# A change to a kernel

A Trainium2 kernel in Tile for eight cores. Each change is traced through the code before it is run; then its result is given, and at the end why.

## The kernel

This version passes the check below. Lines that stand in the diff are not repeated here, as marked.

~~~python
# ... lines 1 to 3 stand in the diff
from concourse import mybir
DT = mybir.dt
# ... lines 6 to 14 stand in the diff
def input_shard_spec():
    return {"adj": (("core_a", "core_b", "hbm"), None)}
def kernel(tc, ins, outs):
    nc = tc.nc
# ... lines 19 to 383 stand in the diff
~~~

## The check

Each version is built for the chip and then run in the instruction-level simulator with its race detector on. The run must end, and the outputs must be finite and agree with the reference within bounds. A version can fail by a data race, a semaphore race, a deadlock, NaN or inf, wrong values, a read of memory that it has not written, or a refusal by the build. The simulator fills memory that was never written with NaN and refuses most reads of bytes that still belong to an earlier tile. Tile gives a tile its slot at its first write; tiles of one tag take their slots in the order in which the code first writes them, while other ready work may be reordered; a deadlock over slots is found when the kernel is built. The race detector takes semaphore waits and drains, with what follows from them, as order. Queue order serves between TensorE's matmuls and transposes, except in the row-tile case below; on another engine it does not order a compute instruction's write after an earlier compute instruction's read, whatever the distance. It also counts as data races, when nothing orders them, two engines on one PSUM bank and 32-partition quadrant, reads included; two matmuls from different row tiles of one tiling mode into one bank and quadrant; and two Pool instructions in which different Q7 cores both read or both write the same 16 partitions, the cores being counted from each operand's start partition. A wait on an engine's compute instruction covers its earlier compute instructions. Most reads of SBUF or PSUM bytes last written under another tensor's name are refused, padding included.

## Change 1, to the kernel above

~~~diff
--- before.py
+++ after.py
@@ -1,3 +1,4 @@
+import ml_dtypes
 import numpy as np
 import concourse.bass as bass
 import concourse.tile as tile
@@ -6,9 +7,7 @@
 ALU = mybir.AluOpType
 AF = mybir.ActivationFunctionType
 AX = mybir.AxisListType
-N = 4096
-D = 64
-R = 8
+ET = mybir.EngineType
 NB = 8
 CUT = 100.0
 EPS = 1e-5
@@ -19,365 +18,462 @@
     bf, f32, i16 = DT.bfloat16, DT.float32, DT.int16
     x, adj = ins["x"], ins["adj"]
     out = outs[0]
+    pe = nc.tensor
     eye = np.eye(128, dtype=np.float32)
     tri = np.zeros((128, 128), dtype=np.float32)
     for p in range(128):
         tri[p, :p] = -128.0
     cen = np.kron(np.eye(2), np.eye(64) - 1.0 / 64.0).astype(np.float32)
-    consts_np = np.concatenate([eye, tri, np.full((128, 128), -128.0, np.float32), cen, -128.0 * eye], axis=1)
+    consts_np = np.concatenate(
+        [eye, tri, np.full((128, 128), -128.0, np.float32), -128.0 * eye, cen], axis=1
+    ).astype(ml_dtypes.bfloat16)
     consts_d = nc.inline_tensor(consts_np, name="consts_np")
-    with tc.sbuf_pool(name="big", bufs=1) as big, tc.sbuf_pool(name="work", bufs=2) as work:
+    with (
+        tc.sbuf_pool(name="big", bufs=1) as big,
+        tc.sbuf_pool(name="l0", bufs=3) as l0,
+        tc.sbuf_pool(name="lw", bufs=2) as lw,
+        tc.psum_pool(name="ps", bufs=1) as psp,
+    ):
+        banks = [psp.tile([128, 512], f32, name=f"bank{i}") for i in range(8)]
         consts = big.tile([128, 640], bf, name="consts")
-        nc.gpsimd.dma_start(out=consts[:], in_=consts_d[:])
+        nc.scalar.dma_start(out=consts[:], in_=consts_d[:])
         ident = consts[:, 0:128]
         triw = consts[:, 128:256]
         onesw = consts[:, 256:384]
-        cenw = consts[:, 384:512]
-        m128 = consts[:, 512:640]
+        m128 = consts[:, 384:512]
+        cenw = consts[:, 512:640]
         xall = big.tile([128, NB, 256], bf, name="xall")
         adjr = [big.tile([128, 4, 512], bf, name=f"adjr{a}") for a in range(NB)]
         adjv = adj[:, :].rearrange("(p q) c -> p q c", q=4)
+        sync_order = tc.manual_schedule(engines={ET.SP})
+        sync_order.__enter__()
         for a in reversed(range(NB)):
             nc.sync.dma_start(out=adjr[a][:], in_=adjv[:, :, 512 * a : 512 * a + 512])
-        nc.scalar.dma_start(out=xall[:], in_=x[:, :].rearrange("(a p t) f -> p a (t f)", a=NB, p=128))
+            if a == NB - 2:
+                nc.sync.dma_start(out=xall[:], in_=x[:, :].rearrange("(a p t) f -> p a (t f)", a=NB, p=128))
         xown = big.tile([128, 4, 64], bf, name="xown")
         pid = nc.gpsimd.partition_id()
         nc.gpsimd.dma_start(
             out=xown[:], in_=x[bass.ds(pid * 512, 512), :].rearrange("(p t) f -> p t f", t=4)
         )
-        ones_row = big.tile([2, 256], bf, name="ones_row")
-        nc.vector.memset(ones_row[:], 1.0)
+        zt = big.tile([128, 512], bf, name="zt")
+        nc.vector.memset(zt[:], 0.0)
         ones64 = big.tile([128, 64], bf, name="ones64")
         nc.vector.memset(ones64[:], 1.0)
+        ones2 = big.tile([2, 128], bf, name="ones2")
+        nc.vector.memset(ones2[:], 1.0)
         epst = big.tile([128, 1], f32, name="epst")
         nc.vector.memset(epst[:], EPS)
-        gath = [big.tile([128, NB, 256], bf, name=f"gath{k}") for k in range(5)]
+        gath = [[big.tile([128, NB, 128], bf, name=f"gath{k}{c}") for c in range(2)] for k in range(5)]
         adjT = [big.tile([128, 4, 512], bf, name=f"adjT{a}") for a in range(NB)]
-        def bd_tile(name):
-            t = big.tile([128, 128], bf, name=name)
+        def bd_load(name, n, src):
+            t = big.tile([128, n, 128], bf, name=name)
             nc.gpsimd.memset(t[:], 0.0)
-            return t
-        def bd_fill(t, src, bias=None):
             for h in range(2):
                 s = slice(64 * h, 64 * h + 64)
-                if bias is None:
-                    nc.vector.tensor_copy(t[s, s], src[s, :])
+                nc.sync.dma_start(out=t[s, :, s], in_=src)
+            return t
+        one = lambda w: w[:, :].unsqueeze(1)
+        w0 = bd_load("w0", 1, one(ins["L0_gnn_weight"]))
+        b0 = big.tile([128, 1], bf, name="b0")
+        for h in range(2):
+            nc.sync.dma_start(
+                out=b0[64 * h : 64 * h + 64, :], in_=ins["L0_gnn_bias"][:].rearrange("(f o) -> f o", o=1)
+            )
+        gru_in = []
+        for k in (1, 2):
+            wd = bd_load(f"W{k}", 1, one(ins[f"L1_gnn_W{k}"]))
+            wih = bd_load(f"wih{k}", 3, ins[f"L1_gnn_wih{k}"][:, :].rearrange("(g o) f -> o g f", g=3))
+            whh = bd_load(f"whh{k}", 3, ins[f"L1_gnn_whh{k}"][:, :].rearrange("(g o) f -> o g f", g=3))
+            bt = big.tile([2, 4, 2, 64], bf, name=f"bt{k}")
+            nc.gpsimd.memset(bt[:], 0.0)
+            bi = ins[f"L1_gnn_bih{k}"][:].rearrange("(o g f) -> o g f", o=1, g=3)
+            bh = ins[f"L1_gnn_bhh{k}"][:].rearrange("(o g f) -> o g f", o=1, g=3)
+            for h in range(2):
+                nc.sync.dma_start(out=bt[0:1, 0:3, h, :], in_=bi)
+                nc.sync.dma_start(out=bt[1:2, 0:2, h, :], in_=bh[:, 0:2, :])
+                nc.sync.dma_start(out=bt[1:2, 3, h, :], in_=bh[:, 2, :])
+            gru_in.append((wd, wih, whh, bt))
+        w2 = bd_load("w2", 1, one(ins["L2_gnn_W"]))
+        w3 = bd_load("w3", 2, ins["L3_gnn_W"][:, :].rearrange("o (s f) -> o s f", s=2))
+        sync_order.__exit__(None, None, None)
+        def bview(i, n):
+            return banks[i][:].bitcast(bf)[:, 0:n]
+        def mm(o, lhsT, rhs, start, stop):
+            pe.matmul(o, lhsT=lhsT, rhs=rhs, start=start, stop=stop, skip_group_check=True)
+        w02T = big.tile([128, 256], bf, name="w02T")
+        w02c = big.tile([128, 256], bf, name="w02c")
+        w0c, w2c = w02c[:, 0:128], w02c[:, 128:256]
+        w3c = big.tile([128, 2, 128], bf, name="w3c")
+        gru = []
+        prep = []
+        def prep_a():
+            ps = bview(6, 256)
+            pe.transpose(ps[:, 0:128], w0[:, 0, :], ident)
+            pe.transpose(ps[:, 128:256], w2[:, 0, :], ident)
+            nc.vector.tensor_copy(w02T[:], ps)
+        def prep_b():
+            ps = banks[7][:, 0:256]
+            mm(ps[:, 0:128], w02T[:, 0:128], cenw, True, True)
+            mm(ps[:, 128:256], w02T[:, 128:256], cenw, True, True)
+            nc.vector.tensor_copy(w02c[:], ps)
+        def prep_c():
+            ps = banks[6][:, 0:256]
+            mm(ps[:, 0:128], w3[:, 0, :], cenw, True, True)
+            mm(ps[:, 128:256], w3[:, 1, :], cenw, True, True)
+            nc.vector.tensor_tensor(w3c[:, 0, :], ps[:, 0:128], cenw, op=ALU.add)
+            nc.vector.tensor_copy(w3c[:, 1, :], ps[:, 128:256])
+        prep += [prep_a, prep_b, prep_c]
+        for k in range(2):
+            wd, wih, whh, bt = gru_in[k]
+            wihT = big.tile([128, 384], bf, name=f"wihT{k}")
+            wh = big.tile([128, 3, 128], bf, name=f"wh{k}")
+            WT = big.tile([128, 128], bf, name=f"WT{k}")
+            wi = big.tile([128, 3, 128], bf, name=f"wi{k}")
+            gru.append((wi, wh, bt))
+            def p1(wih=wih, wihT=wihT):
+                ps = bview(7, 384)
+                for g in range(3):
+                    pe.transpose(ps[:, 128 * g : 128 * g + 128], wih[:, g, :], ident)
+                nc.vector.tensor_copy(wihT[:], ps)
+            def p2(whh=whh, wh=wh):
+                ps = bview(6, 384)
+                for g in range(3):
+                    pe.transpose(ps[:, 128 * g : 128 * g + 128], whh[:, g, :], ident)
+                nc.scalar.copy(wh[:].rearrange("p g o -> p (g o)"), ps)
+            def p3(wd=wd, WT=WT):
+                ps = bview(7, 128)
+                pe.transpose(ps, wd[:, 0, :], ident)
+                nc.vector.tensor_copy(WT[:], ps)
+            def p4(WT=WT, wihT=wihT, wi=wi):
+                ps = banks[6][:, 0:384]
+                mm(ps, WT[:], wihT[:], True, True)
+                nc.scalar.copy(wi[:].rearrange("p g o -> p (g o)"), ps)
+            prep += [p1, p2, p3, p4]
+        vl0 = l0.tile([128, 512], bf, name="vl")
+        nc.gpsimd.memset(vl0[:], 0.0)
+        nc.gpsimd.memset(vl0[0:1, :], -CUT)
+        vl = {0: vl0}
+        M, S2, V, W, G = {}, {}, {}, {}, {}
+        agg0 = banks[5][:, 0:256]
+        def tr(k, t):
+            a = NB - 1 - k
+            i = (2 * k + t // 2) % 3
+            if t == 0:
+                M[k] = l0.tile([128, 4, 512], bf, name="m")
+                S2[k] = l0.tile([128, 2, 512], bf, name="s2")
+                V[k] = l0.tile([128, 512], bf, name="v")
+                W[k] = l0.tile([128, 4, 512], i16, name="w")
+            pt = bview(i, 1024).rearrange("p (t n) -> p t n", t=2)
+            for q in range(4):
+                o = 256 * (q % 2) + 128 * (q // 2)
+                pe.transpose(pt[:, t % 2, o : o + 128], adjr[a][:, q, t::4], ident)
+            if t % 2 == 1:
+                dst = adjT[a][:, t - 1 : t + 1, :]
+                if t == 3 and (k == 0 or k % 4 == 3):
+                    nc.vector.tensor_copy(dst, pt)
                 else:
-                    nc.vector.tensor_scalar(t[s, s], src[s, :], bias[s, :], None, op0=ALU.add)
-        def center_fill(t, src):
-            ssum = work.tile([128, 1], f32, name="ssum")
-            nc.vector.reduce_sum(ssum[:], src, axis=AX.X)
-            nmean = work.tile([128, 1], f32, name="nmean")
-            nc.vector.tensor_scalar(nmean[:], ssum[:], -1.0 / 64.0, None, op0=ALU.mult)
-            bd_fill(t, src, nmean)
-        wq = nc.gpsimd
-        with tc.psum_pool(name="wps", bufs=1) as wps:
-            w0 = big.tile([128, 64], bf, name="w0")
+                    nc.scalar.copy(dst, pt)
+        def mask(k, tp):
+            a = NB - 1 - k
+            m = M[k]
+            nc.vector.tensor_scalar(
+                m[:, 2 * tp : 2 * tp + 2, :], adjT[a][:, 2 * tp : 2 * tp + 2, :], 0.0, None, op0=ALU.not_equal
+            )
+            nc.vector.tensor_tensor(S2[k][:, tp, :], m[:, 2 * tp, :], m[:, 2 * tp + 1, :], op=ALU.add)
+            if tp == 1:
+                eng = nc.vector if k == 0 else nc.gpsimd
+                eng.tensor_tensor(V[k][:], S2[k][:, 0, :], S2[k][:, 1, :], op=ALU.add)
+                if k < NB - 1:
+                    vl[k + 1] = l0.tile([128, 512], bf, name="vl")
+                    nc.gpsimd.tensor_tensor(vl[k + 1][:], vl[k][:], V[k][:], op=ALU.add)
+        def chain(k, s):
+            t = 3 - s
+            ch = banks[3 + k % 2][:]
+            if s == 0:
+                mm(ch, onesw, vl[k][:], True, False)
+                mm(ch, triw, V[k][:], False, True)
+            else:
+                mm(ch, m128, M[k][:, t + 1, :], False, True)
+            if t != 0:
+                G[k, t] = l0.tile([128, 512], i16, name="g")
+                nc.scalar.activation(G[k, t][:], ch, AF.Relu)
+            else:
+                nc.vector.scalar_tensor_tensor(W[k][:, t, :], ch, 0.0, M[k][:, t, :], op0=ALU.max, op1=ALU.mult)
+        def gate(k, s):
+            t = 3 - s
+            if t != 0:
+                nc.vector.tensor_tensor(
+                    W[k][:, t, :].bitcast(bf), G[k, t][:].bitcast(bf), M[k][:, t, :], op=ALU.mult
+                )
+        def agg(k, s):
+            t, a = 3 - s, NB - 1 - k
             for h in range(2):
-                wq.dma_start(out=w0[64 * h : 64 * h + 64, :], in_=ins["L0_gnn_weight"][:, :])
-            w0c = bd_tile("w0c")
-            center_fill(w0c, w0[:])
-            b0 = big.tile([1, 2, 64], bf, name="b0")
-            for h in range(2):
-                wq.dma_start(out=b0[:, h, :], in_=ins["L0_gnn_bias"][:].unsqueeze(0))
-            b0s = work.tile([1, 1], f32, name="b0s")
-            nc.vector.reduce_sum(b0s[:], b0[:, 0, :], axis=AX.X)
-            b0m = work.tile([1, 1], f32, name="b0m")
-            nc.vector.tensor_scalar(b0m[:], b0s[:], -1.0 / 64.0, None, op0=ALU.mult)
-            b0c = big.tile([1, 128], bf, name="b0c")
-            nc.vector.tensor_scalar(b0c[:], b0[:].rearrange("o h f -> o (h f)"), b0m[:], None, op0=ALU.add)
-            gru = []
-            for k in (1, 2):
-                Wd = big.tile([128, 64], bf, name=f"Wd{k}")
+                mm(
+                    agg0[64 * h : 64 * h + 64, :], xall[:, a, 64 * t : 64 * t + 64],
+                    W[k][:, t, 256 * h : 256 * h + 256].bitcast(bf),
+                    k == 0 and s == 0, k == NB - 1 and s == 3,
+                )
+        order = {ET.PE, ET.Activation, ET.DVE}
+        with tc.manual_schedule(engines=order):
+            for _ in range(5):
+                mm(banks[7][:], zt[:, 0:128], zt[:], True, True)
+            for t in range(4):
+                tr(0, t)
+            mask(0, 0)
+            mask(0, 1)
+            for t in range(4):
+                tr(1, t)
+            mask(1, 0)
+            steps = {}
+            for k in range(NB):
+                for s in range(4):
+                    steps[4 * k + (k % 2) + 2 * s] = (k, s)
+            for u in range(39):
+                if u - 2 in steps:
+                    agg(*steps[u - 2])
+                if u in steps:
+                    chain(*steps[u])
+                if u - 1 in steps:
+                    gate(*steps[u - 1])
+                kk, t = u // 4 + 2, u % 4
+                if kk < NB:
+                    tr(kk, t)
+                if t == 0 and kk - 1 < NB:
+                    mask(kk - 1, 1)
+                if t == 3 and kk < NB:
+                    mask(kk, 0)
+                if u >= 26 and prep:
+                    prep.pop(0)()
+            while prep:
+                prep.pop(0)()
+        PN, TF, GT, AG = (4, 6), (4, 6), (2, 3), (0, 1)
+        DPS = 7
+        cs = [slice(0, 128), slice(128, 256)]
+        with (
+            tc.collective(
+                replica_groups=[list(range(8))], shared_outs=[g[:] for gg in gath for g in gg], sems=10
+            ) as cc,
+            tc.manual_schedule(engines={ET.PE}),
+        ):
+            pairs = [(a, t) for a in range(NB) for t in range(4)]
+            left = list(pairs)
+            def fill(n):
+                for _ in range(n):
+                    if left:
+                        a, t = left.pop(0)
+                        for h in range(2):
+                            mm(
+                                banks[DPS][64 * h : 64 * h + 64, 0:256], ones64[:],
+                                adjT[a][:, t, 256 * h : 256 * h + 256], (a, t) == (0, 0), not left,
+                            )
+                    else:
+                        mm(banks[5][:, 0:256], zt[:, 0:128], zt[:, 0:256], True, True)
+            def pn(c):
+                return banks[PN[c]][:, 0:128]
+            def tf(c, i=0):
+                return banks[TF[c]][:].bitcast(bf)[:, 512 + 128 * i : 640 + 128 * i]
+            def gt(c, i):
+                return banks[GT[c]][:, 128 * i : 128 * i + 128]
+            def ag(c):
+                return banks[AG[c]][:, 0:128]
+            def to_feat(node, c, dst, i=0, eng=None):
+                pe.transpose(tf(c, i), node, ident)
+                nc.scalar.copy(dst, tf(c, i))
+            def layer_norm(c, outs_):
+                ss = lw.tile([128, 2], f32, name=f"ss{c}")
                 for h in range(2):
-                    wq.dma_start(out=Wd[64 * h : 64 * h + 64, :], in_=ins[f"L1_gnn_W{k}"][:, :])
-                wT = {}
-                for nm in ("wih", "whh"):
-                    wd = big.tile([64, 3, 2, 64], bf, name=f"{nm}d{k}")
-                    for h in range(2):
-                        wq.dma_start(
-                            out=wd[:, :, h, :],
-                            in_=ins[f"L1_gnn_{nm}{k}"][:, :].rearrange("(g o) f -> o g f", g=3),
-                        )
-                    ps = wps.tile([128, 3, 64], bf, name="wtp")
-                    for g in range(3):
-                        nc.tensor.transpose(
-                            ps[:, g, :], wd[:, g, :, :].rearrange("o h f -> o (h f)"), ident[0:64, 0:64]
-                        )
-                    sb = big.tile([128, 3, 64], bf, name=f"{nm}T{k}")
-                    nc.vector.tensor_copy(sb[:], ps[:])
-                    wT[nm] = sb
-                psw = wps.tile([64, 128], bf, name="wwp")
-                nc.tensor.transpose(psw[:], Wd[:], ident)
-                WT = big.tile([64, 128], bf, name=f"WT{k}")
-                nc.vector.tensor_copy(WT[:], psw[:])
-                psc = wps.tile([128, 192], f32, name="wcp")
-                nc.tensor.matmul(
-                    psc[:], lhsT=WT[:], rhs=wT["wih"][0:64, :, :].rearrange("k g o -> k (g o)"), start=True, stop=True
-                )
-                wi, wh = [], []
-                for g in range(3):
-                    t = bd_tile(f"wi{k}{g}")
-                    bd_fill(t, psc[:, 64 * g : 64 * g + 64])
-                    wi.append(t)
-                    t = bd_tile(f"wh{k}{g}")
-                    bd_fill(t, wT["whh"][:, g, :])
-                    wh.append(t)
-                brz = big.tile([2, 2, 2, 64], bf, name=f"brz{k}")
-                bin_ = big.tile([1, 2, 64], bf, name=f"bin{k}")
-                bhn = big.tile([1, 2, 64], bf, name=f"bhn{k}")
-                bi, bh = ins[f"L1_gnn_bih{k}"], ins[f"L1_gnn_bhh{k}"]
-                for h in range(2):
-                    wq.dma_start(out=brz[0:1, :, h, :], in_=bi[0:128].rearrange("(o g f) -> o g f", o=1, g=2))
-                    wq.dma_start(out=brz[1:2, :, h, :], in_=bh[0:128].rearrange("(o g f) -> o g f", o=1, g=2))
-                    wq.dma_start(out=bin_[:, h, :], in_=bi[128:192].unsqueeze(0))
-                    wq.dma_start(out=bhn[:, h, :], in_=bh[128:192].unsqueeze(0))
-                gru.append((wi, wh, brz, bin_, bhn))
-            w2 = big.tile([128, 64], bf, name="w2")
-            for h in range(2):
-                wq.dma_start(out=w2[64 * h : 64 * h + 64, :], in_=ins["L2_gnn_W"][:, :])
-            w2c = bd_tile("w2c")
-            center_fill(w2c, w2[:])
-            w3 = big.tile([64, 2, 2, 64], bf, name="w3")
-            for h in range(2):
-                wq.dma_start(out=w3[:, :, h, :], in_=ins["L3_gnn_W"][:, :].rearrange("o (s f) -> o s f", s=2))
-            w3c = []
-            for s in range(2):
-                ps = wps.tile([128, 64], bf, name="w3p")
-                nc.tensor.transpose(ps[:], w3[:, s, :, :].rearrange("o h f -> o (h f)"), ident[0:64, 0:64])
-                t = bd_tile(f"w3c{s}")
-                center_fill(t, ps[:])
-                w3c.append(t)
-        with (
-            tc.psum_pool(name="ptp", bufs=2) as ptp,
-            tc.psum_pool(name="pch", bufs=3) as pch,
-            tc.psum_pool(name="pag", bufs=1) as pag,
-            tc.sbuf_pool(name="l0", bufs=3) as l0,
-        ):
-            vl = l0.tile([128, 512], bf, name="vl")
-            nc.vector.memset(vl[:], 0.0)
-            nc.vector.memset(vl[0:1, :], -CUT)
-            agg0 = pag.tile([128, 256], f32, name="agg0")
-            for a in reversed(range(NB)):
-                for tp in range(2):
-                    pt = ptp.tile([128, 2, 512], bf, name="pt")
-                    for t in range(2):
-                        for q in range(4):
-                            nc.tensor.transpose(
-                                pt[:, t, 256 * (q % 2) + 128 * (q // 2) : 256 * (q % 2) + 128 * (q // 2) + 128], adjr[a][:, q, 2 * tp + t :: 4], ident
-                            )
-                    if tp == 0:
-                        nc.scalar.copy(adjT[a][:, 0:2, :], pt[:])
-                    else:
-                        nc.vector.tensor_copy(adjT[a][:, 2:4, :], pt[:])
-                m = l0.tile([128, 4, 512], bf, name="m")
-                nc.vector.tensor_scalar(m[:], adjT[a][:], 0.0, None, op0=ALU.not_equal)
-                s2 = l0.tile([128, 2, 512], bf, name="s2")
-                nc.vector.tensor_tensor(s2[:], m[:, 0:2, :], m[:, 2:4, :], op=ALU.add)
-                v = l0.tile([128, 512], bf, name="v")
-                nc.vector.tensor_tensor(v[:], s2[:, 0, :], s2[:, 1, :], op=ALU.add)
-                ch = pch.tile([128, 512], f32, name="ch")
-                nc.tensor.matmul(ch[:], lhsT=triw, rhs=v[:], start=True, stop=False, skip_group_check=True)
-                nc.tensor.matmul(ch[:], lhsT=onesw, rhs=vl[:], start=False, stop=True, skip_group_check=True)
-                if a > 0:
-                    vl2 = l0.tile([128, 512], bf, name="vl")
-                    nc.vector.tensor_tensor(vl2[:], vl[:], v[:], op=ALU.add)
-                    vl = vl2
-                w = l0.tile([128, 4, 512], i16, name="w")
-                for t in reversed(range(4)):
-                    if t < 3:
-                        nc.tensor.matmul(
-                            ch[:], lhsT=m128, rhs=m[:, t + 1, :], start=False, stop=True, skip_group_check=True
-                        )
-                    if t % 2 == 1:
-                        g = l0.tile([128, 512], i16, name="g")
-                        nc.scalar.activation(g[:], ch[:], AF.Relu)
-                        nc.vector.tensor_tensor(
-                            w[:, t, :].bitcast(bf), g[:].bitcast(bf), m[:, t, :], op=ALU.mult
-                        )
-                    else:
-                        nc.vector.scalar_tensor_tensor(
-                            w[:, t, :], ch[:], 0.0, m[:, t, :], op0=ALU.max, op1=ALU.mult
-                        )
-                    for h in range(2):
-                        nc.tensor.matmul(
-                            agg0[64 * h : 64 * h + 64, :],
-                            lhsT=xall[:, a, 64 * t : 64 * t + 64],
-                            rhs=w[:, t, 256 * h : 256 * h + 256].bitcast(bf),
-                            start=(a == NB - 1 and t == 3),
-                            stop=(a == 0 and t == 0),
-                            skip_group_check=True,
-                        )
-            agg0s = big.tile([128, 256], bf, name="agg0s")
-            nc.scalar.mul(agg0s[:], agg0[:], float(2.0 ** (127 - CUT)))
-        def permT(t):
-            return t.rearrange("p (c h) f -> p c h f", c=2)
-        with (
-            tc.psum_pool(name="pb", bufs=1) as pb,
-            tc.sbuf_pool(name="lw", bufs=2) as lw,
-            tc.collective(replica_groups=[list(range(8))], shared_outs=[g[:] for g in gath], sems=5) as cc,
-        ):
-            def to_feat(node, name):
-                ps = pb.tile([128, 2, 128], bf, name="tf")
-                for c in range(2):
-                    nc.tensor.transpose(ps[:, c, :], node[:, 2 * c : 2 * c + 2, :].rearrange("p h f -> p (h f)"), ident)
-                sb = big.tile([128, 256], bf, name=name)
-                nc.vector.tensor_copy(sb[:], ps[:].rearrange("k c p -> k (c p)"))
-                return sb
-            def node_mm(ps, terms, rank1=None):
-                for c in range(2):
-                    n = len(terms) + (rank1 is not None)
-                    for i, (ft, wt) in enumerate(terms):
-                        nc.tensor.matmul(
-                            ps[:, c, :], lhsT=ft[:, 128 * c : 128 * c + 128], rhs=wt,
-                            start=(i == 0), stop=(i == n - 1), skip_group_check=True,
-                        )
-                    if rank1 is not None:
-                        nc.tensor.matmul(
-                            ps[:, c, :], lhsT=ones_row[0:1, 0:128], rhs=rank1, start=False, stop=True,
-                            skip_group_check=True,
-                        )
-            def layer_norm(ps, name, extra=None):
-                sq = lw.tile([128, 256], bf, name="sq")
-                nc.scalar.activation(sq[:], ps[:].rearrange("p c k -> p (c k)"), AF.Square)
-                ss = lw.tile([128, 4], f32, name="ss")
-                nc.vector.reduce_sum(ss[:], sq[:].rearrange("p (g f) -> p g f", f=64), axis=AX.X)
-                sd = lw.tile([128, 4], f32, name="sd")
+                    sq = lw.tile([128, 64], bf, name=f"sq{c}{h}")
+                    v = pn(c)[:, 64 * h : 64 * h + 64]
+                    nc.scalar.activation(sq[:], v, AF.Square, accum_out=ss[:, h : h + 1])
+                sd = lw.tile([128, 2], f32, name=f"sd{c}")
                 nc.scalar.activation(sd[:], ss[:], AF.Sqrt, bias=epst[:], scale=1.0 / 64.0)
-                rs = lw.tile([128, 4], f32, name="rs")
+                rs = lw.tile([128, 2], f32, name=f"rs{c}")
                 nc.vector.reciprocal(rs[:], sd[:])
-                res = []
-                psv = ps[:].rearrange("p c (h f) -> p c h f", h=2)
-                for nm, ex in ((name, None),) + (((name + "s", extra),) if extra is not None else ()):
+                pv = pn(c).rearrange("p (h f) -> p h f", h=2)
+                for o, ex in outs_:
                     sc = rs
                     if ex is not None:
-                        sc = lw.tile([128, 4], f32, name="rse")
+                        sc = lw.tile([128, 2], f32, name=f"rse{c}")
                         nc.vector.tensor_tensor(sc[:], rs[:], ex, op=ALU.mult)
-                    o = big.tile([128, 4, 64], bf, name=nm)
-                    scb = sc[:].rearrange("p (c h) -> p c h", c=2).unsqueeze(3).to_broadcast([128, 2, 2, 64])
-                    nc.vector.tensor_tensor(permT(o[:]), psv, scb, op=ALU.mult)
-                    res.append(o)
-                return res
-            def exchange(k, payload):
+                    nc.vector.tensor_tensor(
+                        o.rearrange("p (h f) -> p h f", h=2), pv,
+                        sc[:].unsqueeze(2).to_broadcast([128, 2, 64]), op=ALU.mult,
+                    )
+            def send(k, c, payload):
                 cc.remote_dma_broadcast_einops(
-                    gath[k][:], payload[:].rearrange("p t f -> p (t f)"), remote_sem=cc.sems[k],
-                    repeat="R p f -> S p R f",
+                    gath[k][c][:], payload, remote_sem=cc.sems[2 * k + c], repeat="R p f -> S p R f"
                 )
-                cc.wait_inc(cc.sems[k], 16, acquire=[gath[k][:]])
-            def spmm(lhs, name="agg", post=None):
-                ps = pb.tile([128, 256], f32, name="agg")
+            def recv(k):
+                for c in range(2):
+                    cc.wait_inc(cc.sems[2 * k + c], 16, acquire=[gath[k][c][:]])
+            def spmm(k, p, c, start, stop):
                 for a in range(NB):
-                    for t in range(4):
+                    for t in range(2):
                         for h in range(2):
-                            nc.tensor.matmul(
-                                ps[64 * h : 64 * h + 64, :], lhsT=lhs(a, t),
-                                rhs=adjT[a][:, t, 256 * h : 256 * h + 256],
-                                start=(a == 0 and t == 0),
-                                stop=(a == NB - 1 and t == 3 and post is None),
-                                skip_group_check=True,
+                            mm(
+                                ag(c)[64 * h : 64 * h + 64, :], gath[k][p][:, a, 64 * t : 64 * t + 64],
+                                adjT[a][:, 2 * p + t, 256 * h + 128 * c : 256 * h + 128 * c + 128],
+                                start and (a, t) == (0, 0), stop and (a, t) == (NB - 1, 1),
                             )
-                if post is not None:
-                    nc.tensor.matmul(ps[:], lhsT=ident, rhs=post, start=False, stop=True, skip_group_check=True)
-                return ps
-            xoT = to_feat(xown, "xoT")
-            pn = pb.tile([128, 2, 128], f32, name="pn")
-            node_mm(pn, [(xoT, cenw), (agg0s, w0c[:])], rank1=b0c[:])
-            (x1,) = layer_norm(pn, "x1")
-            exchange(0, x1)
-            x1T = to_feat(x1, "x1T")
-            dps = spmm(lambda a, t: ones64[:])
-            deg = big.tile([128, 256], f32, name="deg")
-            nc.vector.tensor_scalar(deg[:], dps[:], 1.0, None, op0=ALU.add)
-            rdeg = big.tile([128, 256], f32, name="rdeg")
-            nc.vector.reciprocal(rdeg[:], deg[:])
-            dcl = big.tile([128, 256], f32, name="dcl")
-            nc.vector.tensor_scalar(dcl[:], rdeg[:], 0.0, 1e35, op0=ALU.max, op1=ALU.min)
-            dsq = big.tile([128, 256], f32, name="dsq")
-            nc.scalar.activation(dsq[:], dcl[:], AF.Sqrt)
-            dinv = big.tile([128, 256], f32, name="dinv")
-            nc.vector.scalar_tensor_tensor(dinv[:], deg[:], 0.0, dsq[:], op0=ALU.is_gt, op1=ALU.mult)
-            dinvb = big.tile([128, 256], bf, name="dinvb")
-            nc.vector.tensor_copy(dinvb[:], dinv[:])
-            dnp = pb.tile([128, 2, 128], bf, name="tf")
-            for c in range(2):
-                nc.tensor.transpose(dnp[:, c, :], dinvb[:, 128 * c : 128 * c + 128], ident)
-            dnode = big.tile([128, 4], f32, name="dnode")
-            nc.vector.tensor_copy(
-                dnode[:].rearrange("p (c h) -> p c h", c=2),
-                dnp[:].rearrange("p c (h f) -> p c h f", h=2)[:, :, :, 0],
-            )
-            def gru_layer(k, g, hT):
-                wi, wh, brz, bin_, bhn = gru[k]
-                pr = pb.tile([128, 256], f32, name="pr")
-                pz = pb.tile([128, 256], f32, name="pz")
-                pi = pb.tile([128, 256], f32, name="pi")
-                ph = pb.tile([128, 256], f32, name="ph")
-                fl = lambda t: t.rearrange("o h f -> o (h f)")
-                for i, ps in ((0, pr), (1, pz)):
-                    nc.tensor.matmul(ps[:], lhsT=fl(brz[:, i, :, :]), rhs=ones_row[:], start=True, stop=False, skip_group_check=True)
-                    nc.tensor.matmul(ps[:], lhsT=wh[i][:], rhs=hT[:], start=False, stop=False, skip_group_check=True)
-                nc.tensor.matmul(pi[:], lhsT=fl(bin_[:]), rhs=ones_row[0:1, :], start=True, stop=False, skip_group_check=True)
-                nc.tensor.matmul(ph[:], lhsT=fl(bhn[:]), rhs=ones_row[0:1, :], start=True, stop=False, skip_group_check=True)
-                nc.tensor.matmul(ph[:], lhsT=wh[2][:], rhs=hT[:], start=False, stop=True, skip_group_check=True)
-                hn = lw.tile([128, 256], f32, name="hn")
-                nc.vector.tensor_copy(hn[:], ph[:])
-                ag = spmm(lambda a, t: gath[g][:, a, 64 * t : 64 * t + 64])
-                ags = lw.tile([128, 256], bf, name="ags")
-                nc.vector.tensor_copy(ags[:], ag[:])
-                for i, ps in ((0, pr), (2, pi), (1, pz)):
-                    nc.tensor.matmul(ps[:], lhsT=wi[i][:], rhs=ags[:], start=False, stop=True, skip_group_check=True)
-                r = lw.tile([128, 256], f32, name="r")
-                nc.scalar.activation(r[:], pr[:], AF.Sigmoid)
-                z = lw.tile([128, 256], bf, name="z")
-                nc.scalar.activation(z[:], pz[:], AF.Sigmoid)
-                omz = lw.tile([128, 256], bf, name="omz")
-                nc.scalar.activation(omz[:], pz[:], AF.Sigmoid, scale=-1.0)
-                t1 = lw.tile([128, 256], f32, name="t1")
-                nc.vector.tensor_tensor(t1[:], r[:], hn[:], op=ALU.mult)
-                t2 = lw.tile([128, 256], f32, name="t2")
-                nc.vector.tensor_tensor(t2[:], t1[:], pi[:], op=ALU.add)
-                zx = lw.tile([128, 256], bf, name="zx")
-                nc.vector.tensor_tensor(zx[:], z[:], hT[:], op=ALU.mult)
-                n = lw.tile([128, 256], bf, name="n")
+            def node(name):
+                return big.tile([128, 2, 128], bf, name=name)
+            def feat(name):
+                return big.tile([128, 256], bf, name=name)
+            xoT = feat("xoT")
+            xown2 = xown[:].rearrange("p (c h) f -> p c (h f)", c=2)
+            for c in range(2):
+                pe.transpose(tf(c), xown2[:, c, :], ident)
+                nc.vector.tensor_scalar(xoT[:, cs[c]], tf(c), b0[:], None, op0=ALU.add)
+            agg0s = feat("agg0s")
+            for c in range(2):
+                (nc.scalar.mul if c else nc.vector.tensor_scalar_mul)(
+                    agg0s[:, cs[c]], agg0[:, cs[c]], float(2.0 ** (127 - CUT))
+                )
+            x1, x1T = node("x1"), feat("x1T")
+            for c in range(2):
+                mm(pn(c), xoT[:, cs[c]], cenw, True, False)
+                mm(pn(c), agg0s[:, cs[c]], w0c, False, True)
+            for c in range(2):
+                layer_norm(c, [(x1[:, c, :], None)])
+                send(0, c, x1[:, c, :])
+            recv(0)
+            fill(9)
+            for c in range(2):
+                to_feat(x1[:, c, :], c, x1T[:, cs[c]])
+            def gru_pre(k, c, hT):
+                wi, wh, bt = gru[k]
+                for i in range(4):
+                    mm(gt(c, i), bt[:, i, :, :].rearrange("o h f -> o (h f)"), ones2[:], i == 0, False)
+                    if i != 2:
+                        mm(gt(c, i), wh[:, min(i, 2), :], hT[:, cs[c]], False, i == 3)
+            def gru_post(k, c, hT):
+                wi, wh, bt = gru[k]
+                ags = lw.tile([128, 128], bf, name=f"ags{c}")
+                nc.vector.tensor_copy(ags[:], ag(c))
+                for i in (0, 2, 1):
+                    mm(gt(c, i), wi[:, i, :], ags[:], False, True)
+                r = lw.tile([128, 128], f32, name=f"r{c}")
+                nc.scalar.activation(r[:], gt(c, 0), AF.Sigmoid)
+                z = lw.tile([128, 128], bf, name=f"z{c}")
+                nc.scalar.activation(z[:], gt(c, 1), AF.Sigmoid)
+                omz = lw.tile([128, 128], bf, name=f"omz{c}")
+                nc.scalar.activation(omz[:], gt(c, 1), AF.Sigmoid, scale=-1.0)
+                t1 = lw.tile([128, 128], f32, name=f"t1{c}")
+                nc.vector.tensor_tensor(t1[:], r[:], gt(c, 3), op=ALU.mult)
+                t2 = lw.tile([128, 128], f32, name=f"t2{c}")
+                nc.vector.tensor_tensor(t2[:], t1[:], gt(c, 2), op=ALU.add)
+                zx = lw.tile([128, 128], bf, name=f"zx{c}")
+                nc.vector.tensor_tensor(zx[:], z[:], hT[:, cs[c]], op=ALU.mult)
+                n = lw.tile([128, 128], bf, name=f"n{c}")
                 nc.scalar.activation(n[:], t2[:], AF.Tanh)
-                t3 = lw.tile([128, 256], bf, name="t3")
+                t3 = lw.tile([128, 128], bf, name=f"t3{c}")
                 nc.vector.tensor_tensor(t3[:], omz[:], n[:], op=ALU.mult)
                 return t3, zx
-            t3, zx = gru_layer(0, 0, x1T)
-            pn1 = pb.tile([128, 2, 128], f32, name="pn")
-            node_mm(pn1, [(zx, ident), (t3, ident)])
-            h1 = big.tile([128, 4, 64], bf, name="h1")
-            nc.vector.tensor_scalar(
-                permT(h1[:]), pn1[:].rearrange("p c (h f) -> p c h f", h=2), 0.0, None, op0=ALU.max
-            )
-            exchange(1, h1)
-            h1T = to_feat(h1, "h1T")
-            t3, zx = gru_layer(1, 1, h1T)
-            hp = lw.tile([128, 256], bf, name="hp")
-            nc.vector.tensor_tensor(hp[:], t3[:], zx[:], op=ALU.add)
-            hr = lw.tile([128, 256], bf, name="hr")
-            nc.vector.tensor_scalar(hr[:], hp[:], 0.0, None, op0=ALU.max)
-            pn2 = pb.tile([128, 2, 128], f32, name="pn")
-            node_mm(pn2, [(x1T, cenw), (hr, cenw)])
-            x2, y2 = layer_norm(pn2, "x2", dnode[:])
-            exchange(2, y2)
-            x2T = to_feat(x2, "x2T")
-            y2T = to_feat(y2, "y2T")
-            ag = spmm(lambda a, t: gath[2][:, a, 64 * t : 64 * t + 64], post=y2T[:])
-            ags = lw.tile([128, 256], bf, name="ags")
-            nc.vector.tensor_tensor(ags[:], ag[:], dinv[:], op=ALU.mult)
-            pn3 = pb.tile([128, 2, 128], f32, name="pn")
-            node_mm(pn3, [(x2T, cenw), (ags, w2c[:])])
-            (x3,) = layer_norm(pn3, "x3")
-            exchange(3, x3)
-            x3T = to_feat(x3, "x3T")
-            ag = spmm(lambda a, t: gath[3][:, a, 64 * t : 64 * t + 64])
-            ags = lw.tile([128, 256], bf, name="ags")
-            nc.vector.tensor_tensor(ags[:], ag[:], rdeg[:], op=ALU.mult)
-            pn4 = pb.tile([128, 2, 128], f32, name="pn")
-            node_mm(pn4, [(x3T, cenw), (x3T, w3c[0][:]), (ags, w3c[1][:])])
-            (x4,) = layer_norm(pn4, "x4")
-            exchange(4, x4)
-            nc.sync.dma_start(
-                out=out[:, :].rearrange("(a p t) f -> p a (t f)", a=NB, p=128), in_=gath[4][:]
-            )
+            for c in range(2):
+                gru_pre(0, c, x1T)
+            fill(7)
+            for c in range(2):
+                spmm(0, 0, c, True, False)
+            spmm(0, 1, 0, False, True)
+            tz = [gru_post(0, 0, x1T)]
+            spmm(0, 1, 1, False, True)
+            tz.append(gru_post(0, 1, x1T))
+            fill(4)
+            h1, h1T = node("h1"), feat("h1T")
+            for c in range(2):
+                t3, zx = tz[c]
+                mm(pn(c), zx[:], ident, True, False)
+                mm(pn(c), t3[:], ident, False, True)
+                nc.vector.tensor_scalar(h1[:, c, :], pn(c), 0.0, None, op0=ALU.max)
+                send(1, c, h1[:, c, :])
+                fill(4)
+            recv(1)
+            for c in range(2):
+                to_feat(h1[:, c, :], c, h1T[:, cs[c]])
+            for c in range(2):
+                gru_pre(1, c, h1T)
+            fill(len(left))
+            deg = big.tile([128, 256], f32, name="deg")
+            rdeg = big.tile([128, 256], f32, name="rdeg")
+            dcl = big.tile([128, 256], f32, name="dcl")
+            dsq = big.tile([128, 256], f32, name="dsq")
+            dinv = big.tile([128, 256], f32, name="dinv")
+            dinvb = big.tile([128, 256], bf, name="dinvb")
+            nc.vector.tensor_scalar(deg[:], banks[DPS][:, 0:256], 1.0, None, op0=ALU.add)
+            for c in range(2):
+                nc.vector.reciprocal(rdeg[:, cs[c]], deg[:, cs[c]])
+            nc.vector.tensor_scalar(dcl[:], rdeg[:], 0.0, 1e35, op0=ALU.max, op1=ALU.min)
+            nc.scalar.activation(dsq[:], dcl[:], AF.Sqrt)
+            nc.vector.scalar_tensor_tensor(dinv[:], deg[:], 0.0, dsq[:], op0=ALU.is_gt, op1=ALU.mult)
+            nc.vector.tensor_copy(dinvb[:], dinv[:])
+            dnode = big.tile([128, 2, 2], f32, name="dnode")
+            for c in range(2):
+                spmm(1, 0, c, True, False)
+            spmm(1, 1, 0, False, True)
+            for c in range(2):
+                pe.transpose(tf(c, 1), dinvb[:, cs[c]], ident)
+                nc.vector.tensor_copy(dnode[:, c, :], tf(c, 1).rearrange("p (h f) -> p h f", h=2)[:, :, 0])
+            tz = [gru_post(1, 0, h1T)]
+            spmm(1, 1, 1, False, True)
+            tz.append(gru_post(1, 1, h1T))
+            x2, y2, x2T, y2T = node("x2"), node("y2"), feat("x2T"), feat("y2T")
+            for c in range(2):
+                mm(pn(c), x1T[:, cs[c]], cenw, True, False)
+            fill(4)
+            for c in range(2):
+                t3, zx = tz[c]
+                hp = lw.tile([128, 128], bf, name=f"hp{c}")
+                nc.vector.tensor_tensor(hp[:], t3[:], zx[:], op=ALU.add)
+                hr = lw.tile([128, 128], bf, name=f"hr{c}")
+                nc.vector.tensor_scalar(hr[:], hp[:], 0.0, None, op0=ALU.max)
+                mm(pn(c), hr[:], cenw, False, True)
+                fill(2)
+            for c in range(2):
+                layer_norm(c, [(y2[:, c, :], dnode[:, c, :]), (x2[:, c, :], None)])
+                send(2, c, y2[:, c, :])
+            recv(2)
+            fill(4)
+            for c in range(2):
+                to_feat(y2[:, c, :], c, y2T[:, cs[c]])
+                to_feat(x2[:, c, :], c, x2T[:, cs[c]], i=1)
+            fill(6)
+            def tail(k, scale, w):
+                for c in range(2):
+                    spmm(k, 0, c, k != 2, False)
+                for c in range(2):
+                    spmm(k, 1, c, False, True)
+                    ags = lw.tile([128, 128], bf, name=f"ags{c}")
+                    nc.vector.tensor_tensor(ags[:], ag(c), scale[:, cs[c]], op=ALU.mult)
+                    if c == 0:
+                        a0 = ags
+                    else:
+                        fill(1)
+                    if c == 1:
+                        mm(pn(0), a0[:], w, False, True)
+                        fill(2)
+                        mm(pn(1), ags[:], w, False, True)
+                fill(6)
+            for c in range(2):
+                mm(ag(c), ident, y2T[:, cs[c]], True, False)
+                mm(pn(c), x2T[:, cs[c]], cenw, True, False)
+            tail(2, dinv, w2c)
+            x3, x3T = node("x3"), feat("x3T")
+            for c in range(2):
+                layer_norm(c, [(x3[:, c, :], None)])
+                send(3, c, x3[:, c, :])
+            recv(3)
+            for c in range(2):
+                to_feat(x3[:, c, :], c, x3T[:, cs[c]])
+            for c in range(2):
+                mm(pn(c), x3T[:, cs[c]], w3c[:, 0, :], True, False)
+            fill(8)
+            tail(3, rdeg, w3c[:, 1, :])
+            x4 = node("x4")
+            for c in range(2):
+                layer_norm(c, [(x4[:, c, :], None)])
+                send(4, c, x4[:, c, :])
+            recv(4)
+            outv = out[:, :].rearrange("(a p c h) f -> c p a (h f)", a=NB, p=128, c=2)
+            for c in range(2):
+                (nc.scalar if c else nc.sync).dma_start(out=outv[c], in_=gath[4][c][:])
~~~

### Trace

1. Hunks in order.
 - Imports add `ml_dtypes`; `N`, `D`, `R` go; `ET` is added.
 - `consts_np` becomes bf16 with `m128` and `cenw` swapped, and is loaded from ACT.
 - Pools become `big`, `l0` (3), `lw` (2), plus eight one-bank PSUM tiles.
 - `xall`, the weights and the biases load on SP under a manual order; `gath` becomes 5 x 2 tiles.
 - Weight preparation becomes block-diagonal `prep` closures on banks 6 and 7.
 - Layer 0 becomes a hand pipeline: `tr` on banks 0-2, `chain` on 3-4, `agg` on 5.
 - The collective part is split by `c`: PN/TF on banks 4 and 6, GT on 2 and 3, AG on 0 and 1, degree on 7, ten semaphores.

2. Space. `adjr` and `adjT` take 32768 B each per partition, `gath` 10 x 2048 = 20480. `l0` takes 3 x (1024+4096+2048+1024+4096+1024) = 39936, and `xall` 4096. With small tiles this is about 171 KiB against 208 KiB. PSUM is 8 x 2048 B, exactly full, with no other PSUM pool left.

3. DMA dtypes. `nc.sync` and `nc.scalar` may not cast. `x` and `adj` already went to bf tiles over those queues in the passing version. The constants are converted with `.astype(ml_dtypes.bfloat16)`. The weights formerly went through Pool, which may cast. The input dtypes of the weights are not printed; nothing printed shows a cast there.

4. Load shapes. `t[s, :, s]` is [64,n,64]; the sources are [64,1,64], [64,3,64] and, for L3, [64,2,64]. `bt[0:1,0:3,h,:]` takes [1,3,64]; `bt[1:2,0:2,h,:]` takes [1,2,64]; `bt[1:2,3,h,:]` takes [1,64]. Rows (0,3) and (1,2) stay zero from the Pool memset of `bt`. So i=2 carries only the input n bias and i=3 only the hidden one, as `bin_` and `bhn` did. The off-diagonal blocks of each `bd_load` tile are zeroed too.

5. Weight algebra. `w02T` holds W0^T and W2^T; `mm(ps, w02T, cenw)` gives W·cen, the old row centring. `mm(ps, w3[:,s,:], cenw)` gives W3_s^T·cen, and adding `cenw` folds in the old `(x3T, cenw)` term. `WT` and `wihT` give W·wih^T for all three gates. The bias enters as (x^T + b0)·cen, equal to the old `b0c`. Its `[128,1]` scalar is bf16; the Trainium skill on VectorE states that a pointer scalar may have its own 1/2/4-byte dtype.

6. Pipeline step table. u = 4k + k%2 + 2s: k=0 gives 0,2,4,6; k=1 gives 5,7,9,11; k=2 gives 8,10,12,14; k=7 gives 29,31,33,35. No key collides. `agg(7,3)` falls on u=37, inside `range(39)`. Bank 3 ends k=0 at u=6 and restarts at 8; bank 4 ends k=1 at 11 and restarts at 13.

7. Can slot reuse deadlock under the manual order? `M[k]` is first written by `mask(k,0)` at u=4k-5 and needs the slot of `M[k-3]`. For `M[3]`, u=7, and the last reader of `M[0]` is the `scalar_tensor_tensor` at u=6. For `M[4]`, u=11, and the last reader of `M[1]` is `chain(1,3)`, also u=11. This is the tightest place: in the loop body `chain(*steps[u])` is written before `mask(kk, 0)`, so it closes. For `M[7]`, u=23; `M[4]` ends at 22. `W[k]` starts at 4k+k%2+1, while `W[k-3]` is last read no later than 4k-3. `G` lives from u to u+1, with three slots. `vl[k+1]` at u=4(k-1) needs `vl[k-2]`, last used near 4k-8.

8. Is everything produced before it is read? `V[k]` is written at u=4(k-1), before `chain(k,0)` at 4k or later. `vl[k]` comes from `mask(k-1,1)`, u=4(k-2). k=0 and k=1 are covered by the lines before the loop and by u=0. The last calls are `tr(7,3)` and `mask(7,0)` at u=23, and `mask(7,1)` at 24. `adjT` is filled at t=1 and t=3, each ahead of its mask. The prep list has 3+8=11 entries, popped at u=26..36, so it is finished at the collective.

9. Values in the chain. onesw·vl opens the bank and triw·V adds, the same sum in another order. `m128` adds M[t+1]. For t=2 the relu now goes through `G`, with the same int16 form and a product by 0 or 1. Inputs to the count additions are small integers, exact in bf16.

10. Pool additions. `tensor_tensor` on Pool reads and writes SBUF only, all operands from partition 0. `vl0[0:1,:]` after the full memset also starts at partition 0, so core 0 serves both. No core overlap appears.

11. has_written on PN/TF. A bf16 transpose clears its bank's bits, by the Trainium skill on PSUM, so a transpose between the two matmuls of an open `pn` group would lose the first term. Layer 0: both `tf(c)` transposes precede the `pn` matmuls. h1: `zx` and `t3` are adjacent. x2: the `dinvb` transposes come before `mm(pn(c), x1T..., True, False)`; after it stand only `fill(4)`, `fill(2)` and the closing matmul, and those fills use bank 5. x3 and x4: `to_feat` precedes the opening matmul and `tail` holds no transpose. `manual_schedule(engines={ET.PE})` holds this order. `tf` sits at bytes 1024-1535, `pn` at 0-511, so the data is disjoint.

12. Other groups. In `gt`, `start` is `i == 0` only: it clears the bank, and slices 1-3 overwrite at their first matmul. K=2 and K=128 matmuls there bring no second row tile of one mode. `ag` starts separately per h, that is per pair of quadrants; for k=2 the identity matmul starts and `k != 2` keeps spmm from restarting.

13. Degree fills: 9+7+4+4+4 = 28, then `fill(len(left))` does 4, total 32. `stop` comes on the last, and `deg` is read after it. Bank 7's prep use is over. Later fills write bank 5 after both reads of `agg0`. DVE and ACT reading halves of `agg0` touch one tile, which Tile serializes by bank.

14. Exchange. Payload c holds t = 2c+h; spmm reads `gath[k][p][:, a, 64t..]` against `adjT[a][:, 2p+t, ...]`, consistent. Semaphores 2k+c are each used once, with one wait of 16. Output: `outv[c]` is [128,8,128], matching `gath[4][c]`, row 512a+4p+2c+h.

15. LayerNorm and GRU. `accum_out` targets f32 columns h of `ss`, and both are written before the `Sqrt`. Each `tensor_tensor` has at most one PSUM input. `dnode` takes column 0 of each 64-wide block, as before. `t3`, `zx` and `ags` have tags per c with two slots, enough for their short lives.

16. Weighing. No certain fault was found. The riskiest new access is the shared PN/TF bank, closed by the placement of `mm(pn(c), x1T[:, cs[c]], cenw, True, False)` after the `dinvb` transposes. The tight `M` reuse at u=11 is closed by chain before mask. What remains is the unprinted weight dtype and builder limits. The forecast is a pass.

Verdict before the run: it passes the check (chance of passing: 81 in 100).

### Result

The version passed the check.

## Why change 1 passed

A near version read memory that it had not written, or went out of bounds:

~~~text
concourse.bass_interp.WorkerFailure: Worker process crashed during simulation: 1 (exit code 1), 2 (exit code 1), 3 (exit code 1), 4 (exit code 1), 5 (exit code 1), 6 (exit code 1), 7 (exit code 1), 8 (exit code 1)
Worker 1 raised RuntimeError: Attempt to read data for sbuf tensor s2_273 (id: 69) accessed memory that's uninitialized
(The other workers' errors are in this exception's `raised`, and on stderr.)
~~~

From that version to this one:

~~~diff
--- before.py
+++ after.py
@@ -225,4 +225,5 @@
             for t in range(4):
                 tr(1, t)
+            mask(1, 0)
             steps = {}
             for k in range(NB):
@@ -344,5 +345,5 @@
                 wi, wh, bt = gru[k]
                 for i in range(4):
-                    mm(gt(c, i), bt[:, i, :, :].rearrange("o h f -> o (h f)"), ones2[:], True, False)
+                    mm(gt(c, i), bt[:, i, :, :].rearrange("o h f -> o (h f)"), ones2[:], i == 0, False)
                     if i != 2:
                         mm(gt(c, i), wh[:, min(i, 2), :], hT[:, cs[c]], False, i == 3)
~~~

The layer-0 pipeline could break most easily at its hand-written start. In the loop, `mask(kk, 0)` runs with `kk = u // 4 + 2`, so its first block is k=2. `mask(kk - 1, 1)` already runs at u=0 for k=1. Block 1 therefore gets its first half only from the line `mask(1, 0)` before `steps = {}`.

The near version lacked that line. At u=0, `mask(1, 1)` wrote `S2[1][:, 1, :]` and then formed `V[1]` on Pool from `S2[k][:, 0, :]` and `S2[k][:, 1, :]`. The first of these had never been written. The message names `s2_273` as uninitialized, which fits. The message gives no k, but only `mask` reads `S2`, and block 1 is the only block whose first half has no writer in the near version. `M[1][:, 0:2, :]` would also have lacked a writer. The rule is in the message: such a read of unwritten SBUF is refused.

The second hunk concerns another fault, masked by the first and not run by itself. With `True` for every i, each bias matmul clears the written-bits of the whole bank (PSUM page). The later `wi` matmuls would then overwrite slices 0 to 2, losing their bias terms and, in slices 0 and 1, the hidden terms. `i == 0` clears once, and the other slices overwrite at their first matmul.

On a chip. No chip run of this version is shown, and a pass in the simulator leaves that open.

The trace in hindsight. The forecast was right. Step 8 decides it: it says k=0 and k=1 are "covered by the lines before the loop and by u=0". That holds, though it does not single out `mask(1, 0)`, the line the near version lacked. Step 12 closes the start flag in `gt`. Step 7 calls u=11 "the tightest place"; in fact `M[6]` is equally tight, since `mask(6, 0)` and `chain(3, 3)`, the last matmul reader of `M[3]`, both fall on u=19. The same order, chain before mask, closes it. The other recounted figures hold: 39936 B for `l0`, 11 prep entries at u=26 to 36, and 28 fills plus 4. Step 3 rested on weight dtypes that are not printed, and the pass settles that the build accepts those loads.

To carry over. When a loop is turned into a hand-written software pipeline, list for each early block which half is written before the loop and which inside it, and check that every half has a writer before its first read. Where several accumulation groups are open at once in one PSUM bank and the same quadrants, check that only the first matmul issued there carries the start flag.
